# A change to a kernel

A Trainium2 kernel in Tile. Each change is traced through the code before it is run; then its result is given, and at the end why.

## The inputs

From the reference program:

~~~python
kernel_name = 'mk_flamingo_gated_d2_seqx_r2_a54e1a'
~~~

The reference program's inputs, by name, type and shape:

~~~text
x: float32 [8, 224, 512]
ctx_1024: float32 [8, 750, 512]
mask_BxSxS2_bf1: bool [8, 224, 750]
g_xattn: float32 [2]
g_ffn: float32 [2]
L0_xattn_Wq: float32 [512, 512]
L0_xattn_Wk: float32 [512, 512]
L0_xattn_Wv: float32 [512, 512]
L0_xattn_Wo: float32 [512, 512]
L0_ffn_w1: float32 [2048, 512]
L0_ffn_conv_w: float32 [2048, 1, 3]
L0_ffn_conv_b: float32 [2048]
L0_ffn_w2: float32 [512, 2048]
L1_xattn_Wq: float32 [512, 512]
L1_xattn_Wkv: float32 [512, 1024]
L1_xattn_Wo: float32 [512, 512]
L1_ffn_w_gate: float32 [1408, 512]
L1_ffn_w_up: float32 [1408, 512]
L1_ffn_w_down: float32 [512, 1408]
~~~

## The kernel

This version passes the check below. Parts that the changes do not touch are left out, as marked.

~~~python
from contextlib import ExitStack
import concourse.bass as bass
import concourse.tile as tile
from concourse import mybir
from concourse.masks import make_identity
F32 = mybir.dt.float32
BF16 = mybir.dt.bfloat16
U8 = mybir.dt.uint8
I32 = mybir.dt.int32
AF = mybir.ActivationFunctionType
ALU = mybir.AluOpType
AX = mybir.AxisListType
B, S, D = 8, 224, 512
M = 750
TP = 112
TF = 128
NF = B * S // TF
NT = S // TP
KC = D // 128
MH = M // 2
CP = 125
NKT = M // CP
HID0 = 2048
NC0 = HID0 // 128
HID1 = 1408
NC1 = HID1 // 128
CW = 352
QW = 704
BLK = 16
EPS = 1e-5
ROUND = 12582912.0
EXPONENT = 0x7F800000
STEP = 1.5 * 2.0**22
DOWN = 1.0 - 2.0**-23
MASKED = 3.0e38
class Net:
    def __init__(self, ctx, tc, t, out):
        self.ctx, self.tc, self.nc, self.t, self.out = ctx, tc, tc.nc, t, out
        self.flip = 0
    def pool(self, stack, name, bufs=1, side=None, space=None):
        kw = {}
        if side is not None:
            kw["side"] = side
        if space is not None:
            kw["space"] = space
        return stack.enter_context(self.tc.tile_pool(name=name, bufs=bufs, **kw))
    def ps(self, tag, shape, dtype=F32):
        pool, bufs = (self.psum, {"m": 2, "t": 1}[tag]) if tag in "mt" else self.core[tag]
        return pool.tile(shape, dtype, tag=tag, name=f"ps_{tag}", bufs=bufs)
    def psum_pool(self, stack, **tags):
        pool = self.pool(stack, "core", space=bass.MemoryType.PSUM)
        self.core = {tag: (pool, bufs) for tag, bufs in tags.items()}
    def evac(self, dst, src):
        self.flip ^= 1
        if self.flip:
            self.nc.scalar.copy(dst, src)
        else:
            self.nc.vector.tensor_copy(dst, src)
    def setup(self):
        nc, t = self.nc, self.t
        c = self.pool(self.ctx, "const", side="left")
        self.small = self.pool(self.ctx, "small", bufs=4, side="left")
        self.psum = self.pool(self.ctx, "psum", space=bass.MemoryType.PSUM)
        self.ident = c.tile([128, 128], F32, name="ident")
        make_identity(nc, self.ident)
        self.ident16 = c.tile([128, 128], BF16, name="ident16")
        nc.vector.tensor_copy(self.ident16, self.ident)
        self.pick = [c.tile([128, KC, CP], BF16, name=f"pick{n}") for n in range(2)]
        self.spread_r = c.tile([128, KC, 128], BF16, name="spread")
        for g in range(KC):
            for heads, pick in zip((16, 8), self.pick):
                one = c.tile([128, 1], F32, name="one", bufs=2)
                rows = self.ident.rearrange("p (h r) -> p h r", h=heads // KC)
                nc.vector.tensor_reduce(one, rows[:, :, 3 * g : 3 * g + 3], AX.XY, ALU.add)
                nc.vector.tensor_copy(pick[:, g, :], one.to_broadcast([128, CP]))
            own = c.tile([128, 2], F32, name="own", bufs=2)
            rows = self.ident.rearrange("p (h r) -> p h r", h=2)
            nc.vector.tensor_reduce(own, rows[:, :, 12 + 3 * g : 15 + 3 * g], AX.X, ALU.add)
            nc.vector.tensor_copy(
                self.spread_r[:, g, :].rearrange("p (h r) -> p h r", h=2),
                own.unsqueeze(2).to_broadcast([128, 2, 64]),
            )
        self.stat = [
            [c.tile([TP, NT, 128], BF16, name=f"stat{layer}_{n}") for n in range(2)]
# ... lines 85 to 88 left out
        self.ones = c.tile([128, 128], F32, name="ones")
        nc.gpsimd.memset(self.ones, 1.0)
        self.neghalf = c.tile([128, NT], F32, name="neghalf")
        nc.gpsimd.memset(self.neghalf, -0.5)
        graw = c.tile([128, 4], F32, name="graw")
        nc.sync.dma_start(out=graw, in_=t["gates"])
        self.gate = c.tile([128, 4], F32, name="gate")
        nc.scalar.activation(self.gate, graw, AF.Tanh)
        self.cw = c.tile([128, NC0, 3], F32, name="cw")
        self.cb = c.tile([128, NC0], F32, name="cb")
# ... lines 99 to 101 left out
        self.mid = [dram.tile([S, D], F32, name=f"mid{b}") for b in range(B)]
        self.last = dram.tile([B * S, D], F32, name="last")
        self.wd = dram.tile([128, NC1, D], F32, name="wd_quantized")
        self.xp = self.pool(self.ctx, "x", side="left")
    def load_x(self, src):
        x = self.xp.tile([TP, NT, D], F32, name="x", bufs=3)
        self.nc.sync.dma_start(out=x, in_=src.rearrange("(t p) d -> p t d", p=TP))
        return x
    def store_x(self, dst, x):
        self.nc.sync.dma_start(out=dst.rearrange("(t p) d -> p t d", p=TP), in_=x)
    def norm_stats(self, x):
        nc = self.nc
        mv = self.small.tile([TP, NT, 2], F32, name="mv")
        for i in range(NT):
            st = self.small.tile([TP, 6], F32, name="st")
            nc.vector.bn_stats(st, x[:, i, :])
            nc.vector.bn_aggr(mv[:, i, :], st)
        ve = self.small.tile([TP, NT], F32, name="ve")
        nc.vector.tensor_scalar(ve, mv[:, :, 1], EPS, None, ALU.add)
        rstd = self.small.tile([TP, NT], F32, name="rstd")
        nc.gpsimd.tensor_tensor(rstd, ve, self.neghalf[:TP], ALU.pow)
        return mv, rstd
    def normed(self, pool, x, i, mv, rstd):
        xn = pool.tile([TP, D], F32, name="xn")
        self.nc.vector.tensor_scalar(
            xn, x[:, i, :], mv[:, i, 0:1], rstd[:, i : i + 1], ALU.subtract, ALU.mult
        )
        return xn
    def transposed(self, dst, src, i):
        nc = self.nc
        half = src.dtype == BF16
        pt = self.ps("t", [128, KC, TP], BF16 if half else F32)
        ident = self.ident16 if half else self.ident
        for k in range(KC):
            nc.tensor.transpose(pt[:, k, :], src[:, k * 128 : (k + 1) * 128], ident[:TP, :TP])
        nc.scalar.copy(dst[:, :, i * TP : (i + 1) * TP], pt)
    def diagonals(self, cols):
        diags = []
        for col in cols:
            diags.append(self.small.tile([TP, TP], F32, name="diag", bufs=2))
            self.nc.vector.tensor_scalar(diags[-1], self.ident[:TP, :TP], col, None, ALU.mult)
        return diags
    def spread(self, dst, diags):
        nc = self.nc
        pb = self.ps("t", [128, S])
        for i, diag in enumerate(diags):
            nc.tensor.matmul(
                pb[:, i * TP : (i + 1) * TP], lhsT=self.ones[:TP, :], rhs=diag, start=True, stop=True
            )
        nc.scalar.copy(dst, pb)
    def pin(self):
        last = {}
        for ins in list(self.nc.cur_bb.bb.instructions):
            if ins.engine not in (
                mybir.EngineType.PE,
                mybir.EngineType.DVE,
                mybir.EngineType.Activation,
            ):
                continue
            if ins.engine in last:
                self.tc.add_manual_dep(
                    ins,
                    last[ins.engine].name,
                    mybir.DependencyInfo(
                        mybir.DependencyClass.NoSync, mybir.DependencyReason.DATA
                    ),
                    reason="traced order",
                )
            last[ins.engine] = ins
    def piece(self, queues):
# ... lines 172 to 182 left out
        return None
    def fill(self, us, *queues):
        while self.owed < us and self.piece(queues) is not None:
            pass
        self.owed = max(self.owed - us, 0)
    def pace(self, us, *queues):
        while self.behind < us and self.piece(queues) is not None:
            if self.apart:
                break
    def finish(self, queue):
        while self.piece([queue]) is not None:
            pass
        self.owed = 0
    def weight(self, name, ap):
        w = self.wpool.tile([128, KC, D], F32, name=name)
        self.nc.sync.dma_start(out=w, in_=ap.rearrange("(k p) e -> p k e", p=128))
        self.w[name] = w
    def load_ctx(self, n, c):
        ctx_b = self.t["ctx"][n % B].rearrange("(k p) m -> p k m", p=128)
        cx = self.att.tile([128, KC, MH], F32, name="cx", bufs=2)
        self.nc.sync.dma_start(out=cx, in_=ctx_b[:, :, c * MH : (c + 1) * MH])
        self.jobs.setdefault(n, {"b": n % B, "cx": []})["cx"].append(cx)
    def load_rest(self, n):
        b, job = n % B, self.jobs[n]
        job["x"] = self.load_x(self.t["x"][b] if n < B else self.mid[b])
        if n >= B:
            job["raw"] = self.load_masks(b)
    def keys(self, n, c, g):
        nc, job = self.nc, self.jobs[n]
        if "kT" not in job:
            job["kT"] = [
                self.att.tile([128, M], F32, name="kT", bufs=2 * KC) for _ in range(KC)
# ... lines 215 to 228 left out
    def queries(self, n):
        nc, pool, job = self.nc, self.att, self.jobs[n]
# ... lines 231 to 233 left out
        xnT = pool.tile([128, KC, S], F32, name="xnT")
# ... lines 235 to 239 left out
        qT = job["qT"] = pool.tile([128, KC, S], F32, name="qT", bufs=2)
        for g0 in range(0, KC, 2):
# ... lines 242 to 255 left out
    def keys_queries(self, n):
        q = self.queries(n)
        for c in range(2):
            for g in range(KC):
                yield from self.keys(n, c, g)
                if (c, g) in ((0, 0), (0, 1), (0, 3), (1, 0), (1, 1)):
                    yield next(q)
                if (c, g) == (1, 2):
                    yield from q
    def values(self, n):
        nc, job = self.nc, self.jobs[n]
        v = job["v"] = []
        for j in range(NKT):
            v.append(self.att.tile([CP, D], F32, name="v", bufs=NKT))
            c, at = divmod(j * CP, MH)
            pv = self.ps("m", [CP, D])
            for k in range(KC):
                nc.tensor.matmul(
                    pv,
                    lhsT=job["cx"][c][:, k, at : at + CP],
                    rhs=self.w["wv"][:, k, :],
                    start=k == 0,
                    stop=k == KC - 1,
                )
                if k < KC - 1:
                    yield 0.86, 0
            self.copy(v[j], pv)
            if n + 1 < 2 * B:
                if j % (NKT // 2) == NKT // 2 - 1:
                    self.load_ctx(n + 1, c)
                if j == NKT // 2 - 1:
                    self.load_rest(n + 1)
            yield 0.86, 0
    def project_out(self, n):
        nc, job = self.nc, self.jobs[n]
        x, aT = job["x"], job["aT"]
        for i in range(NT):
            po = self.ps("m", [TP, D])
            for g in range(KC):
                nc.tensor.matmul(
                    po,
                    lhsT=aT[:, g, i * TP : (i + 1) * TP],
                    rhs=self.w["wo"][:, g, :],
                    start=g == 0,
                    stop=g == KC - 1,
                )
                if g < KC - 1:
                    yield 0.86, 0
            xi = x[:, i, :]
            gcol = n // B
            nc.vector.scalar_tensor_tensor(
                xi, po, self.gate[:TP, gcol : gcol + 1], xi, ALU.mult, ALU.add
            )
            yield 0.86, 0.9
        if n >= B:
            b = job["b"]
            self.store_x(self.last[b * S : (b + 1) * S, :], x)
    def stat_rows(self, n, val):
        nc, pool = self.nc, self.att
        per, some = val.shape[2:]
        st = self.stat[n // B][n % 2]
        rows = st.rearrange("p t (h r) -> p t h r", h=per)[:, :, :, : 3 * some]
        rows = rows.rearrange("p t h (n c) -> p t h n c", c=3)
        left = val
        for part in range(3):
            piece = rows[:, :, :, :, part]
            nc.vector.tensor_copy(piece, left)
            if part < 2:
                rest = pool.tile([TP, NT, per, some], F32, name="rest", bufs=2)
# ... lines 325 to 327 left out
        def transposed():
            pt = self.ps("t", [128, NT, TP], BF16)
            for i in range(NT):
                nc.tensor.transpose(pt[:, i, :], st[:, i, :], self.ident16[:TP, :TP])
            sT = pool.tile([128, S], BF16, name="sT", bufs=2)
            nc.vector.tensor_copy(sT, pt.rearrange("p t q -> p (t q)"))
            return sT
        return transposed
    def weights_minus_max(self, heads, pick, sT, start):
        nc = self.nc
        for score, r, g, _, _ in heads:
            nc.tensor.matmul(
                score,
                lhsT=pick[r, g, :],
                rhs=sT[r, :].unsqueeze(1).to_broadcast([r.stop - r.start, 2, S]),
                start=start,
                stop=False,
            )
        for j in range(2):
            for score, r, _, q, k in heads:
                nc.tensor.matmul(
                    score[:, j * S : (j + 1) * S],
                    lhsT=k[r, j * CP : (j + 1) * CP],
                    rhs=q[r, :],
                    start=False,
                    stop=j == 1,
                )
    def attention16(self, n, early, late, beside):
        nc, pool, job = self.nc, self.att, self.jobs[n]
        kT, qT = job["kT"], job["qT"]
        rows = [slice(h * 32, (h + 1) * 32) for h in range(4)]
        part = pool.tile([TP, NT, KC, 4, 2], F32, name="part")
# ... lines 360 to 362 left out
                    sc = self.ps("quad", [TP, 4, 512])
# ... lines 364 to 380 left out
        val = pool.tile([TP, NT, KC, 4], F32, name="val")
# ... lines 382 to 391 left out
        sT = transposed()
        self.fill(0.7, late)
        self.behind = 0
        aT = job["aT"] = pool.tile([128, KC, S], F32, name="aT")
        for g in range(KC):
            pa = self.ps("pa", [128, 2, S])
            for j0 in range(0, NKT, 2):
                pw = self.ps("quad", [CP, 4, 512])
# ... lines 400 to 404 left out
                p = pool.tile([CP, 4, 2 * S], F32, name="p", bufs=2)
# ... lines 406 to 422 left out
            inv = pool.tile([128, 2, S], F32, name="inv")
# ... lines 424 to 427 left out
    def load_masks(self, b):
        nc, t = self.nc, self.t
        raws = []
        for i in range(NT):
            raws.append(self.att.tile([TP, M], U8, name="mraw", bufs=2))
            nc.sync.dma_start(out=raws[i], in_=t["mask"][b, i * TP : (i + 1) * TP, :])
        rawT = self.att.tile([CP, NKT, S], U8, name="mrawT")
        nc.sync.dma_start(out=rawT, in_=t["maskT"][b].rearrange("(j p) q -> p j q", p=CP))
        return raws, rawT
    def masks(self, raws, rawT):
        nc = self.nc
        masks = []
        for raw in raws:
            mb = self.att.tile([TP, 2, MH], BF16, name="mbias", bufs=2)
            nc.gpsimd.tensor_scalar(
                mb.rearrange("p c k -> p (c k)"), raw, -1.0, MASKED, ALU.add, ALU.mult
            )
            masks.append(mb)
        maskT = self.att.tile([CP, NKT, S], BF16, name="maskT")
        nc.gpsimd.tensor_scalar(maskT, rawT, -1.0, MASKED, ALU.add, ALU.mult)
        return masks, maskT
    def attention8(self, n, early, late, beside):
        self.copy = self.nc.vector.tensor_copy
        nc, pool, job = self.nc, self.att, self.jobs[n]
        kT, qT = job["kT"], job["qT"]
        rows = [slice(h * 64, (h + 1) * 64) for h in range(2)]
        masks, maskT = self.masks(*job["raw"])
        val = pool.tile([TP, NT, 2, 2, KC], F32, name="val8")
        total = pool.tile([TP, NT, 2, KC], F32, name="total")
        for g in range(KC):
            for i in range(NT):
                sc = self.ps("quad", [TP, 4, 512])
                for c in range(2):
                    for h, r in enumerate(rows):
                        nc.tensor.matmul(
                            sc[:, 2 * h + c, :MH],
                            lhsT=qT[r, g, i * TP : (i + 1) * TP],
                            rhs=kT[g][r, c * MH : (c + 1) * MH],
                            start=True,
                            stop=True,
                        )
                for h in range(2):
                    src = sc[:, 2 * h : 2 * h + 2, :MH]
                    mx = self.small.tile([TP, 1], F32, name="mx")
                    nc.vector.tensor_tensor_reduce(
                        out=src,
                        in0=src,
                        in1=masks[i],
                        scale=1.0,
                        scalar=-MASKED,
                        op0=ALU.add,
                        op1=ALU.max,
                        accum_out=mx,
                    )
                    nm = val[:, i, h, 0, g : g + 1]
                    nc.vector.tensor_scalar(nm, mx, -1.0e38, -1.0, ALU.max, ALU.mult)
                    nc.scalar.activation(
                        src, src, AF.Exp, bias=nm, accum_out=total[:, i, h, g : g + 1]
                    )
                self.fill(4.9, early, late)
                if g > 1 if n <= B + 1 else g < 2 and n == 2 * B - 1:
                    self.behind = 0
                    self.pace(0.1, beside)
        nc.vector.reciprocal(val[:, :, :, 1, :], total)
        transposed = self.stat_rows(n, val.rearrange("p t h w g -> p t h (w g)"))
        self.finish(early)
        self.copy = nc.scalar.copy
        self.fill(4.0, late)
        sT = transposed()
        self.fill(0.7, late)
        self.behind = -3.5 if n > B + 1 else 0
        aT = job["aT"] = pool.tile([128, KC, S], F32, name="aT")
        for g0 in range(0, KC, 2):
            heads = [(g, h, rows[h]) for g in (g0, g0 + 1) for h in range(2)]
            pi = self.ps("t", [128, 2, S])
            for g in range(g0, g0 + 2):
                nc.tensor.matmul(
                    pi[:, g - g0, :], lhsT=self.spread_r[:, g, :], rhs=sT, start=True, stop=True
                )
            inv = pool.tile([128, 2, S], F32, name="inv")
            nc.vector.tensor_copy(inv, pi)
            pa = self.ps("pa", [128, 2, S])
            for j0 in range(0, NKT, 2):
                pw = self.ps("quad", [CP, 4, 512])
                for at in range(4):
                    nc.tensor.matmul(
                        pw[:, at, : 2 * S],
                        lhsT=self.ident16[:CP, :CP],
                        rhs=maskT[:, j0 : j0 + 2, :],
                        start=True,
                        stop=False,
                    )
                self.weights_minus_max(
                    [
                        (pw[:, at, : 2 * S], r, g, qT[:, g, :], kT[g][:, j0 * CP : (j0 + 2) * CP])
                        for at, (g, h, r) in enumerate(heads)
                    ],
                    self.pick[1], sT, False,
                )
                p = pool.tile([CP, 4, 2 * S], F32, name="p", bufs=2)
                nc.scalar.activation(p, pw[:, :, : 2 * S], AF.Exp)
                if self.behind > 0:
                    self.behind = max(self.behind - 6.5, 0)
                if n < 2 * B - 1:
                    self.pace(3.0 if n == B else 1.0, beside)
                self.fill({B: 4.5, 2 * B - 1: 4.7}.get(n, 2.3), late)
                self.pace(6.0 if n == B else 1.0, beside)
                for j in (j0, j0 + 1):
                    for at, (g, h, r) in enumerate(heads):
                        col = g * 128 + h * 64
                        nc.tensor.matmul(
                            pa[r, g - g0, :],
                            lhsT=job["v"][j][:, col : col + 64],
                            rhs=p[:, at, (j - j0) * S : (j - j0 + 1) * S],
                            start=j == 0 and g == g0,
                            stop=j == NKT - 1 and g > g0,
                        )
            nc.vector.tensor_tensor(aT[:, g0 : g0 + 2, :], pa, inv, ALU.mult)
        self.finish(late)
    def ternary(self, stage, dst, src):
        nc = self.nc
        part = self.small.tile([128, 8], F32, name="part", bufs=2)
        pieces = []
        for i in range(8):
            pieces.append(stage.tile([128, HID0 // 2], F32, name="wst", bufs=8))
            nc.sync.dma_start(out=pieces[i], in_=src(i))
        for i in range(8):
            nc.vector.tensor_reduce(
                part[:, i : i + 1], pieces[i], AX.X, ALU.add, apply_absolute_value=True
            )
            yield 0, 1.2
        psum = self.ps("t", [128, 8])
        nc.tensor.matmul(psum, lhsT=self.ones, rhs=part, start=True, stop=True)
        tot = self.small.tile([128, 1], F32, name="wtot", bufs=2)
        nc.vector.tensor_reduce(tot, psum, AX.X, ALU.add)
        mean = stage.tile([128, 1], F32, name="wmean", bufs=2)
        nc.vector.tensor_scalar(mean, tot, 1.0 / (D * HID0), 1e-5, ALU.mult, ALU.max)
        inv = self.small.tile([128, 1], F32, name="winv", bufs=2)
        nc.vector.reciprocal(inv, mean)
        for i in range(8):
            ch = pieces[i]
            nc.vector.tensor_scalar(ch, ch, inv, 1.0, ALU.mult, ALU.min)
            nc.vector.tensor_scalar(ch, ch, -1.0, ROUND, ALU.max, ALU.add)
            nc.vector.tensor_scalar(dst(i), ch, ROUND, None, ALU.subtract)
            yield 0, 1.9
        return mean
    def ffn0_weights(self, pool, stage):
        t = self.t
        self.w1 = pool.tile([128, KC, HID0], BF16, name="w1")
        self.w2 = pool.tile([128, NC0, D], BF16, name="w2")
        w2 = self.w2.rearrange("p (i c) e -> p i (c e)", c=4)
        def piece(i):
            return i // 2, slice(i % 2 * (HID0 // 2), (i % 2 + 1) * (HID0 // 2))
        def at(m, i):
            r, cols = piece(i)
            return m[:, r, cols]
        def src(m, i):
            r, cols = piece(i)
            return t[m][r * 128 : (r + 1) * 128, cols]
# ... lines 587 to 589 left out
        self.worth1 = pool.tile([128, 1], F32, name="worth1")
        nc.vector.tensor_scalar(self.worth1, m1, 1.0 / 127.0, None, ALU.mult)
        self.worth2 = pool.tile([128, 1], F32, name="worth2")
# ... lines 593 to 595 left out
    def ffn0_setup(self, pool):
        self.hp = [pool.tile([128, 2, S + 2], F32, name=f"hp{i}") for i in range(2)]
        for h in self.hp:
            self.nc.gpsimd.memset(h, 0.0)
    def row_scales(self, most, least, worth):
        nc = self.nc
        mc = self.small.tile([TP, 1], F32, name="mc")
        nc.vector.tensor_scalar(mc, most, least, None, ALU.max)
        rc = self.small.tile([TP, 1], F32, name="rc")
        nc.vector.reciprocal(rc, mc)
        up = self.small.tile([TP, 1], F32, name="up")
        nc.vector.tensor_scalar(up, rc, 127.0, None, ALU.mult)
        down = self.small.tile([TP, 1], F32, name="down", bufs=6)
        nc.vector.tensor_tensor(down, mc, worth[:TP], ALU.mult)
        return up, down
    def ffn0(self, pool, n):
        nc, job = self.nc, self.jobs[n]
# ... lines 613 to 615 left out
        xqT = pool.tile([128, KC, S], BF16, name="xqT")
        downs, xqs = [], []
        for i in range(NT):
            xn = self.normed(pool, x, i, mv, rstd)
            most = self.small.tile([TP, 1], F32, name="most")
# ... lines 621 to 624 left out
            xqs.append(pool.tile([TP, D], BF16, name="xq", bufs=2))
# ... lines 626 to 632 left out
        bc = pool.tile([128, S], F32, name="bc")
# ... lines 634 to 636 left out
        hs = job["hs"] = pool.tile([128, NC0, S], F32, name="hs")
        mx = pool.tile([128, 2, S], F32, name="hmx")
        top = mx[:, 0, :]
        ys = {}
        def product(g):
# ... lines 642 to 654 left out
            y = ys[g] = pool.tile([128, 2, S], F32, name="y", bufs=3)
# ... lines 656 to 664 left out
        def taps(g):
            hp, y = self.hp[g % len(self.hp)], ys[g]
            for c in range(2):
                for tap, at in ((0, 0), (2, 2)):
                    nc.vector.scalar_tensor_tensor(
                        y[:, c, :],
                        hp[:, c, at : at + S],
                        self.cw[:, 2 * g + c, tap : tap + 1],
                        y[:, c, :],
                        ALU.mult,
                        ALU.add,
                    )
# ... lines 677 to 711 left out
        most = [self.small.tile([TP, 1], F32, name="most") for _ in range(NT)]
# ... lines 713 to 722 left out
        uc = pool.tile([128, S], F32, name="bc")
# ... lines 724 to 728 left out
        for c in range(0, NC0, 4):
# ... lines 730 to 733 left out
            nc.vector.tensor_scalar(
                hq[:, part, :S], hs[:, part, :], ROUND, -ROUND, ALU.add, ALU.add
            )
            yield 0, 1.7
    def ffn0_out(self, n, banks="t"):
        nc, job = self.nc, self.jobs[n]
        x, hq = job["x"], job["hq"]
        for i in range(NT):
            po = self.ps(banks[i % len(banks)], [TP, D])
            for c in range(NC0):
                nc.tensor.matmul(
                    po,
                    lhsT=hq[:, c, i * TP : (i + 1) * TP],
# ... lines 747 to 749 left out
                )
                if c % 4 == 3 and c < NC0 - 1:
                    yield 0.86, 0
            xi = x[:, i, :]
            nc.vector.scalar_tensor_tensor(xi, po, job["downs"][i], xi, ALU.mult, ALU.add)
            yield 0.86, 0.9
        self.store_x(self.mid[job["b"]], x)
    def fp4(self, pool, dst, src, n, bufs=1):
        nc = self.nc
        rows, nb = src.shape[0], n // BLK
        def new(name, width):
            most = D if n <= D else QW
            full = most * width // n
            return pool.tile([rows, full], F32, name=f"{name}{most}", bufs=bufs)[:, :width]
        def blocks(ap):
            return ap.rearrange("p (b k) -> p b k", k=BLK)
        def wide(ap):
            return ap.unsqueeze(2).to_broadcast([rows, nb, BLK])
        most, scale, inv = (new(f"q_{x}", nb) for x in ("most", "scale", "inv"))
        nc.vector.tensor_reduce(most, blocks(src), AX.X, ALU.max, apply_absolute_value=True)
        nc.vector.tensor_scalar(scale, most, 1.0 / 6.0, 1e-12, ALU.mult, ALU.max)
        nc.vector.reciprocal(inv, scale)
        a, e = new("q_a", n), new("q_e", n)
        nc.vector.scalar_tensor_tensor(
            blocks(a), blocks(src), DOWN, wide(inv), ALU.mult, ALU.mult
        )
        nc.vector.tensor_scalar(
            e.bitcast(I32), a.bitcast(I32), EXPONENT, None, ALU.bitwise_and
        )
        nc.vector.tensor_scalar(e, e, 1.0, STEP, ALU.max, ALU.mult)
        nc.vector.tensor_tensor(a, a, e, ALU.add)
        nc.vector.tensor_tensor(a, a, e, ALU.subtract)
        nc.gpsimd.tensor_tensor(blocks(dst), blocks(a), wide(scale), ALU.mult)
    def fp4_weights(self, work, puts):
        nc = self.nc
        pieces = [
            (put, src, r, c0, min(D, n_cols - c0))
            for put, src, n_rows, n_cols in puts
            for r in range(n_rows // 128)
            for c0 in range(0, n_cols, D)
        ]
        def load(n):
            _, src, r, c0, width = pieces[n]
            raw = work.tile([128, D], F32, name="wraw", bufs=2)[:, :width]
            nc.sync.dma_start(out=raw, in_=src[r * 128 : (r + 1) * 128, c0 : c0 + width])
            return raw
        def transposed(n, q):
            put, _, r, c0, width = pieces[n]
            nk = width // 128
            pt = self.ps("t", [128, nk, 128])
            for k in range(nk):
                nc.tensor.transpose(pt[:, k, :], q[:, k * 128 : (k + 1) * 128], self.ident)
            put(pt, c0 // 128, r)
        raw = load(0)
        for n in range(len(pieces)):
            ahead = load(n + 1) if n + 1 < len(pieces) else None
            q = work.tile([128, D], F32, name="wq4", bufs=2)[:, : pieces[n][-1]]
            self.fp4(work, q, raw, pieces[n][-1])
            yield 0, 4.0
            if n:
                transposed(n - 1, before)
                yield 0.45, 0
            raw, before = ahead, q
        transposed(len(pieces) - 1, q)
    def kept(self, dst):
        def put(pt, k, r):
            self.evac(dst[:, k : k + pt.shape[1], r * 128 : (r + 1) * 128], pt)
        return put
    def sent(self, work, dst):
        def put(pt, k, r):
            nk = pt.shape[1]
            some = work.tile([128, 4, 128], F32, name="wsome", bufs=2)
            self.evac(some[:, :nk, :], pt)
            self.nc.sync.dma_start(
                out=dst[:, k : k + nk, r * 128 : (r + 1) * 128], in_=some[:, :nk, :]
            )
        return put
    def ffn1_in(self, work, f, x, xn, xqT, bufs):
        nc = self.nc
        nc.sync.dma_start(out=x, in_=self.last[f * TF : (f + 1) * TF, :])
        st = self.small.tile([TF, 6], F32, name="st1")
        nc.vector.bn_stats(st, x)
        mv = self.small.tile([TF, 2], F32, name="mv1")
        nc.vector.bn_aggr(mv, st)
        ve = self.small.tile([TF, 1], F32, name="ve1")
        nc.vector.tensor_scalar(ve, mv[:, 1:2], EPS, None, ALU.add)
        rstd = self.small.tile([TF, 1], F32, name="rstd1")
        nc.gpsimd.tensor_tensor(rstd, ve, self.neghalf[:, 0:1], ALU.pow)
        yield 0, 1.2
        nc.vector.tensor_scalar(xn, x, mv[:, 0:1], rstd, ALU.subtract, ALU.mult)
        self.fp4(work, xn, xn, D, bufs)
        yield 0, 5.0
        pt = self.ps("t", [128, KC, TF])
        for k in range(KC):
            nc.tensor.transpose(pt[:, k, :], xn[:, k * 128 : (k + 1) * 128], self.ident)
        self.evac(xqT, pt)
        yield 0.45, 0
    def ffn1_hidden(self, xqT, h, gate, banks):
        nc = self.nc
        for c0 in range(0, HID1, CW):
            pg, pu = banks()
            for ps, wt in ((pg, self.wg), (pu, self.wu)):
                for k in range(KC):
                    nc.tensor.matmul(
                        ps[:, :CW],
                        lhsT=xqT[:, k, :],
                        rhs=wt[:, k, c0 : c0 + CW],
                        start=k == 0,
                        stop=k == KC - 1,
                    )
                    if ps is pg or k < KC - 1:
                        yield 0.6, 0
            th = gate()
            nc.scalar.activation(th, pg[:, :CW], AF.Tanh, scale=0.5)
            nc.vector.scalar_tensor_tensor(th, th, 1.0, pg[:, :CW], ALU.add, ALU.mult)
            nc.vector.scalar_tensor_tensor(
                h[:, c0 : c0 + CW], th, 0.5, pu[:, :CW], ALU.mult, ALU.mult
            )
            yield 0.6, 1.2
    def ffn1_out(self, pool, f, x, h, wd):
        nc = self.nc
        hqT = pool.tile([128, NC1, TF], F32, name="hqT", bufs=2)
        for k0 in range(0, NC1, 4):
            nk = min(4, NC1 - k0)
            pt = self.ps("th", [128, nk, TF])
            for k in range(k0, k0 + nk):
                nc.tensor.transpose(pt[:, k - k0, :], h[:, k * 128 : (k + 1) * 128], self.ident)
            self.evac(hqT[:, k0 : k0 + nk, :], pt)
        po = self.ps("m", [TF, D])
        for k in range(NC1):
            nc.tensor.matmul(
                po, lhsT=hqT[:, k, :], rhs=wd[:, k, :], start=k == 0, stop=k == NC1 - 1
            )
        y = pool.tile([TF, D], F32, name="yout", bufs=2)
        nc.vector.scalar_tensor_tensor(y, po, self.gate[:, 3:4], x, ALU.mult, ALU.add)
        nc.sync.dma_start(out=self.out[f * TF : (f + 1) * TF, :], in_=y)
    def ffn1_first(self, work):
        some = self.wpool.tile([128, KC, D], F32, name="wk")
        flat = self.wpool.tile([128, KC * D], F32, name="wq")
        self.head = {
            "x": [some[:, i, :] for i in range(3)],
            "xn": some[:, 3, :],
            "h": [flat[:, :HID1]],
            "xqT": flat[:, HID1 : HID1 + D].rearrange("p (k t) -> p k t", k=KC),
        }
        h = self.head
        yield from self.ffn1_in(work, 0, h["x"][0], h["xn"], h["xqT"], 1)
    def ffn1_head(self, work, beside):
        h = self.head
        flat = self.wpool.tile([128, KC * D], F32, name="wv")
        h["h"].append(flat[:, :HID1])
        def quantized(h):
            for c0 in range(0, HID1, D):
                part = h[:, c0 : min(c0 + D, HID1)]
                self.fp4(work, part, part, part.shape[1])
                yield 0, 4.0
        for f in range(2):
            ahead = self.ffn1_in(work, f + 1, h["x"][f + 1], h["xn"], h["xqT"], 1)
            for i, cost in enumerate(
                self.ffn1_hidden(
                    h["xqT"],
                    h["h"][f],
                    lambda: flat[:, HID1 : HID1 + CW],
                    lambda: [self.ps("m", [TF, CW]) for _ in range(2)],
                )
            ):
                yield cost
                if i % 8 == 7 and i < 16:
                    yield next(ahead)
            yield from ahead
            if f == 0:
                beside.append(quantized(h["h"][f]))
    def ffn1(self, pool, wd):
        def quantized(h):
            for c0 in range(0, HID1, QW):
                self.fp4(pool, h[:, c0 : c0 + QW], h[:, c0 : c0 + QW], QW, bufs=2)
        def banks():
            ps = self.ps("big", [TF, 2, 512])
            return ps[:, 0, :], ps[:, 1, :]
        x, h, xqT = self.head["x"], self.head["h"], self.head["xqT"]
        waiting = [(0, x[0], h[0]), (1, x[1], h[1])]
        x = x[2]
        quantized(h[1])
        for f in range(2, NF):
            h = pool.tile([TF, HID1], F32, name="h", bufs=3)
            for _ in self.ffn1_hidden(
                xqT, h, lambda: pool.tile([TF, CW], F32, name="gth", bufs=2), banks
            ):
                pass
            waiting.append((f, x, h))
            if f + 1 < NF:
                x = pool.tile([TF, D], F32, name="xf", bufs=5)
                xn = pool.tile([TF, D], F32, name="xn1", bufs=2)
                xqT = pool.tile([128, KC, TF], F32, name="xqT1", bufs=2)
                for _ in self.ffn1_in(pool, f + 1, x, xn, xqT, 2):
                    pass
            quantized(h)
            self.ffn1_out(pool, *waiting.pop(0), wd)
        for tile_ in waiting:
            self.ffn1_out(pool, *tile_, wd)
    def run(self):
        t = self.t
        self.setup()
        self.owed, self.behind, self.jobs, self.w = 0, 0, {}, {}
        self.copy = self.nc.scalar.copy
        right, w0 = ExitStack(), ExitStack()
        self.wpool = self.pool(self.ctx, "attw", side="right")
        self.att = self.pool(right, "att", side="right")
        self.psum_pool(right, quad=1, pa=1)
        w0pool = self.pool(w0, "ffn0w", side="left")
        stage_stack = ExitStack()
        sources = (
            {"wk": t["L0_Wk"], "wq": t["L0_Wq"], "wv": t["L0_Wv"], "wo": t["L0_Wo"]},
# ... lines 963 to 973 left out
        for name in ("wq", "wv", "wo"):
            self.weight(name, sources[0][name])
        beside = [self.ffn0_weights(w0pool, self.pool(stage_stack, "stage", side="left"))]
        self.finish([self.keys(0, 0, g) for g in range(KC)] + [self.queries(0), self.keys(0, 1, 0)])
        prep = ExitStack()
        def last_weights():
            w0.close()
            w1pool = self.pool(self.ctx, "ffn1w", side="left")
            self.wg = w1pool.tile([128, KC, HID1], F32, name="wg")
            self.wu = w1pool.tile([128, KC, HID1], F32, name="wu")
            self.ppool = self.pool(prep, "prep", side="left")
            yield from self.fp4_weights(
                self.ppool,
                (
                    (self.kept(self.wg), t["w_gate"], HID1, D),
                    (self.kept(self.wu), t["w_up"], HID1, D),
                    (self.sent(self.ppool, self.wd), t["w_down"], D, HID1),
                ),
            )
        for n in range(2 * B):
            early, late = [self.values(n)], []
            if n == 0:
                early = [self.keys(0, 1, g) for g in range(1, KC)] + early
            if n:
                early.insert(0, self.project_out(n - 1))
            if 2 <= n <= B:
                early.insert(0, self.ffn0_out(n - 2, ("t", "pa")))
            if n + 1 == B:
                self.weight("wk", sources[1]["wk"])
                self.weight("wq", sources[1]["wq"])
            if n == B:
                self.weight("wv", sources[1]["wv"])
            if n == 1:
                stage_stack.close()
                f0pool = self.pool(w0, "ffn0", side="left")
                self.ffn0_setup(f0pool)
            if 1 <= n <= B:
                beside.append(self.ffn0(f0pool, n - 1))
            if n == B:
                beside += [self.ffn0_out(B - 1), last_weights()]
            if n + 1 < 2 * B:
                late.append(self.keys_queries(n + 1))
            else:
                beside.insert(0, self.ffn1_first(self.ppool))
                late.append(self.ffn1_head(self.ppool, beside))
            (self.attention16 if n < B else self.attention8)(n, early, late, beside)
            if n == B:
                self.weight("wo", sources[1]["wo"])
            if n < B:
                self.finish(beside)
        self.finish(beside)
        self.finish([self.project_out(2 * B - 1)])
        self.pin()
        prep.close()
        right.close()
        with ExitStack() as last:
            self.psum_pool(last, big=2, th=1)
            wdpool = self.pool(last, "ffn1d", side="left")
            wd = wdpool.tile([128, NC1, D], F32, name="wd")
            self.nc.sync.dma_start(out=wd, in_=self.wd)
            self.ffn1(self.pool(last, "ffn1", side="right"), wd)
def kernel(
    x,
# ... lines 1037 to 1054 left out
):
# ... lines 1056 to 1058 left out
    def laid(a):
        return np.ascontiguousarray(a)
# ... lines 1061 to 1086 left out
    t = {
        name: nc.dram_tensor(
# ... lines 1089 to 1092 left out
    out = nc.dram_tensor("out_0", (B * S, D), F32, kind="ExternalOutput").ap()
# ... lines 1094 to 1098 left out
~~~

## The check

Each version is built for the chip and then run in the instruction-level simulator with its race detector on. The run must end, and the outputs must be finite and agree with the reference within bounds. A version can fail by a data race, a semaphore race, a deadlock, NaN or inf, wrong values, a read of memory that it has not written, or a refusal by the build. The simulator fills memory that was never written with NaN and refuses most reads of bytes that still belong to an earlier tile. Tile gives a tile its slot at its first write; tiles of one tag take their slots in the order in which the code first writes them, while other ready work may be reordered; a deadlock over slots is found when the kernel is built.

## Change 1, to the kernel above

~~~diff
--- before.py
+++ after.py
@@ -49,7 +49,7 @@
         return pool.tile(shape, dtype, tag=tag, name=f"ps_{tag}", bufs=bufs)
     def psum_pool(self, stack, **tags):
         pool = self.pool(stack, "core", space=bass.MemoryType.PSUM)
-        self.core = {tag: (pool, bufs) for tag, bufs in tags.items()}
+        self.core.update({tag: (pool, bufs) for tag, bufs in tags.items()})
     def evac(self, dst, src):
         self.flip ^= 1
         if self.flip:
@@ -61,6 +61,7 @@
         c = self.pool(self.ctx, "const", side="left")
         self.small = self.pool(self.ctx, "small", bufs=4, side="left")
         self.psum = self.pool(self.ctx, "psum", space=bass.MemoryType.PSUM)
+        self.core = {}
         self.ident = c.tile([128, 128], F32, name="ident")
         make_identity(nc, self.ident)
         self.ident16 = c.tile([128, 128], BF16, name="ident16")
@@ -456,18 +457,18 @@
         total = pool.tile([TP, NT, 2, KC], F32, name="total")
         for g in range(KC):
             for i in range(NT):
-                sc = self.ps("quad", [TP, 4, 512])
+                sc = [self.ps("half", [TP, 2, 512]) for _ in rows]
                 for c in range(2):
                     for h, r in enumerate(rows):
                         nc.tensor.matmul(
-                            sc[:, 2 * h + c, :MH],
+                            sc[h][:, c, :MH],
                             lhsT=qT[r, g, i * TP : (i + 1) * TP],
                             rhs=kT[g][r, c * MH : (c + 1) * MH],
                             start=True,
                             stop=True,
                         )
                 for h in range(2):
-                    src = sc[:, 2 * h : 2 * h + 2, :MH]
+                    src = sc[h][:, :, :MH]
                     mx = self.small.tile([TP, 1], F32, name="mx")
                     nc.vector.tensor_tensor_reduce(
                         out=src,
@@ -484,8 +485,8 @@
                     nc.scalar.activation(
                         src, src, AF.Exp, bias=nm, accum_out=total[:, i, h, g : g + 1]
                     )
-                self.fill(4.9, early, late)
-                if g > 1 if n <= B + 1 else g < 2 and n == 2 * B - 1:
+                self.fill(3.85, early, late)
+                if n > B + 1 or g > 1:
                     self.behind = 0
                     self.pace(0.1, beside)
         nc.vector.reciprocal(val[:, :, :, 1, :], total)
@@ -495,54 +496,67 @@
         self.fill(4.0, late)
         sT = transposed()
         self.fill(0.7, late)
-        self.behind = -3.5 if n > B + 1 else 0
+        self.behind = 0
         aT = job["aT"] = pool.tile([128, KC, S], F32, name="aT")
-        for g0 in range(0, KC, 2):
-            heads = [(g, h, rows[h]) for g in (g0, g0 + 1) for h in range(2)]
-            pi = self.ps("t", [128, 2, S])
-            for g in range(g0, g0 + 2):
-                nc.tensor.matmul(
-                    pi[:, g - g0, :], lhsT=self.spread_r[:, g, :], rhs=sT, start=True, stop=True
+        before = None
+        def values(g, j0, p, pa, inv):
+            for j in (j0, j0 + 1):
+                for h, r in enumerate(rows):
+                    col = g * 128 + h * 64
+                    nc.tensor.matmul(
+                        pa[r, g % 2, :],
+                        lhsT=job["v"][j][:, col : col + 64],
+                        rhs=p[:, h, (j - j0) * S : (j - j0 + 1) * S],
+                        start=j == 0,
+                        stop=j == NKT - 1,
+                    )
+            if g % 2 and j0 + 2 == NKT:
+                nc.vector.tensor_tensor(aT[:, g - 1 : g + 1, :], pa, inv, ALU.mult)
+        for g in range(KC):
+            for j0 in range(0, NKT, 2):
+                pw = self.ps("half", [CP, 2, 512])
+                k = kT[g][:, j0 * CP : (j0 + 2) * CP]
+                self.weights_minus_max(
+                    [(pw[:, h, : 2 * S], r, g, qT[:, g, :], k) for h, r in enumerate(rows)],
+                    self.pick[1], sT, True,
                 )
-            inv = pool.tile([128, 2, S], F32, name="inv")
-            nc.vector.tensor_copy(inv, pi)
-            pa = self.ps("pa", [128, 2, S])
-            for j0 in range(0, NKT, 2):
-                pw = self.ps("quad", [CP, 4, 512])
-                for at in range(4):
-                    nc.tensor.matmul(
-                        pw[:, at, : 2 * S],
-                        lhsT=self.ident16[:CP, :CP],
-                        rhs=maskT[:, j0 : j0 + 2, :],
-                        start=True,
-                        stop=False,
-                    )
-                self.weights_minus_max(
-                    [
-                        (pw[:, at, : 2 * S], r, g, qT[:, g, :], kT[g][:, j0 * CP : (j0 + 2) * CP])
-                        for at, (g, h, r) in enumerate(heads)
-                    ],
-                    self.pick[1], sT, False,
+                both = pw[:, :, : 2 * S]
+                nc.vector.tensor_tensor(
+                    both.rearrange("p h (j q) -> p h j q", j=2),
+                    both.rearrange("p h (j q) -> p h j q", j=2),
+                    maskT[:, j0 : j0 + 2, :].unsqueeze(1).to_broadcast([CP, 2, 2, S]),
+                    ALU.add,
                 )
-                p = pool.tile([CP, 4, 2 * S], F32, name="p", bufs=2)
-                nc.scalar.activation(p, pw[:, :, : 2 * S], AF.Exp)
-                if self.behind > 0:
-                    self.behind = max(self.behind - 6.5, 0)
-                if n < 2 * B - 1:
-                    self.pace(3.0 if n == B else 1.0, beside)
-                self.fill({B: 4.5, 2 * B - 1: 4.7}.get(n, 2.3), late)
-                self.pace(6.0 if n == B else 1.0, beside)
-                for j in (j0, j0 + 1):
-                    for at, (g, h, r) in enumerate(heads):
-                        col = g * 128 + h * 64
+                p = pool.tile([CP, 4, 2 * S], F32, name="p", bufs=2)[:, :2, :]
+                nc.scalar.activation(p, both, AF.Exp)
+                if n <= B + 1:
+                    self.behind = max(self.behind - 3.2, 0)
+                    self.pace(1.5, beside)
+                elif n < 2 * B - 1:
+                    self.behind = 0
+                    self.pace(0.1, beside)
+                self.fill({B: 2.3, 2 * B - 1: 2.4}.get(n, 1.5), late)
+                if n == 2 * B - 1:
+                    self.behind = 0
+                    self.pace(0.1, beside)
+                if before is not None:
+                    values(*before)
+                if g % 2 == 0 and j0 == 0:
+                    pi = self.ps("t", [128, 2, S])
+                    for k in range(2):
                         nc.tensor.matmul(
-                            pa[r, g - g0, :],
-                            lhsT=job["v"][j][:, col : col + 64],
-                            rhs=p[:, at, (j - j0) * S : (j - j0 + 1) * S],
-                            start=j == 0 and g == g0,
-                            stop=j == NKT - 1 and g > g0,
+                            pi[:, k, :],
+                            lhsT=self.spread_r[:, g + k, :],
+                            rhs=sT,
+                            start=True,
+                            stop=True,
                         )
-            nc.vector.tensor_tensor(aT[:, g0 : g0 + 2, :], pa, inv, ALU.mult)
+                    inv = pool.tile([128, 2, S], F32, name="inv")
+                    nc.vector.tensor_copy(inv, pi)
+                    pa = self.ps("pa", [128, 2, S])
+                before = g, j0, p, pa, inv
+        self.fill(2.0, late)
+        values(*before)
         self.finish(late)
     def ternary(self, stage, dst, src):
         nc = self.nc
@@ -754,10 +768,15 @@
             nc.vector.scalar_tensor_tensor(xi, po, job["downs"][i], xi, ALU.mult, ALU.add)
             yield 0.86, 0.9
         self.store_x(self.mid[job["b"]], x)
-    def fp4(self, pool, dst, src, n, bufs=1):
+    def fp4(self, *args):
+        for _ in self.fp4_steps(*args):
+            pass
+    def fp4_steps(self, pool, dst, src, n, bufs=1):
         nc = self.nc
         rows, nb = src.shape[0], n // BLK
         def new(name, width):
+            if isinstance(pool, dict):
+                return pool[name]
             most = D if n <= D else QW
             full = most * width // n
             return pool.tile([rows, full], F32, name=f"{name}{most}", bufs=bufs)[:, :width]
@@ -769,6 +788,7 @@
         nc.vector.tensor_reduce(most, blocks(src), AX.X, ALU.max, apply_absolute_value=True)
         nc.vector.tensor_scalar(scale, most, 1.0 / 6.0, 1e-12, ALU.mult, ALU.max)
         nc.vector.reciprocal(inv, scale)
+        yield 0, 1.0
         a, e = new("q_a", n), new("q_e", n)
         nc.vector.scalar_tensor_tensor(
             blocks(a), blocks(src), DOWN, wide(inv), ALU.mult, ALU.mult
@@ -776,10 +796,12 @@
         nc.vector.tensor_scalar(
             e.bitcast(I32), a.bitcast(I32), EXPONENT, None, ALU.bitwise_and
         )
+        yield 0, 1.1
         nc.vector.tensor_scalar(e, e, 1.0, STEP, ALU.max, ALU.mult)
         nc.vector.tensor_tensor(a, a, e, ALU.add)
         nc.vector.tensor_tensor(a, a, e, ALU.subtract)
         nc.gpsimd.tensor_tensor(blocks(dst), blocks(a), wide(scale), ALU.mult)
+        yield 0, 1.6
     def fp4_weights(self, work, puts):
         nc = self.nc
         pieces = [
@@ -804,8 +826,7 @@
         for n in range(len(pieces)):
             ahead = load(n + 1) if n + 1 < len(pieces) else None
             q = work.tile([128, D], F32, name="wq4", bufs=2)[:, : pieces[n][-1]]
-            self.fp4(work, q, raw, pieces[n][-1])
-            yield 0, 4.0
+            yield from self.fp4_steps(work, q, raw, pieces[n][-1])
             if n:
                 transposed(n - 1, before)
                 yield 0.45, 0
@@ -837,8 +858,8 @@
         nc.gpsimd.tensor_tensor(rstd, ve, self.neghalf[:, 0:1], ALU.pow)
         yield 0, 1.2
         nc.vector.tensor_scalar(xn, x, mv[:, 0:1], rstd, ALU.subtract, ALU.mult)
-        self.fp4(work, xn, xn, D, bufs)
-        yield 0, 5.0
+        yield 0, 0.6
+        yield from self.fp4_steps(work, xn, xn, D, bufs)
         pt = self.ps("t", [128, KC, TF])
         for k in range(KC):
             nc.tensor.transpose(pt[:, k, :], xn[:, k * 128 : (k + 1) * 128], self.ident)
@@ -883,7 +904,7 @@
         y = pool.tile([TF, D], F32, name="yout", bufs=2)
         nc.vector.scalar_tensor_tensor(y, po, self.gate[:, 3:4], x, ALU.mult, ALU.add)
         nc.sync.dma_start(out=self.out[f * TF : (f + 1) * TF, :], in_=y)
-    def ffn1_first(self, work):
+    def ffn1_first(self):
         some = self.wpool.tile([128, KC, D], F32, name="wk")
         flat = self.wpool.tile([128, KC * D], F32, name="wq")
         self.head = {
@@ -893,18 +914,27 @@
             "xqT": flat[:, HID1 : HID1 + D].rearrange("p (k t) -> p k t", k=KC),
         }
         h = self.head
+        work = {"q_a": h["x"][2], "q_e": flat[:, HID1 : HID1 + D]}
+        for i, name in enumerate(("q_most", "q_scale", "q_inv")):
+            at = HID1 + D + i * (D // BLK)
+            work[name] = flat[:, at : at + D // BLK]
         yield from self.ffn1_in(work, 0, h["x"][0], h["xn"], h["xqT"], 1)
     def ffn1_head(self, work, beside):
         h = self.head
         flat = self.wpool.tile([128, KC * D], F32, name="wv")
         h["h"].append(flat[:, :HID1])
+        room = self.att.tile([128, KC, MH], F32, name="cx", bufs=2)
+        room = room.rearrange("p k m -> p (k m)")
+        at, there = 0, {}
+        for name, width in (("a", D), ("e", D), ("most", D // BLK), ("scale", D // BLK), ("inv", D // BLK)):
+            there[f"q_{name}"] = room[:, at : at + width]
+            at += width
         def quantized(h):
             for c0 in range(0, HID1, D):
                 part = h[:, c0 : min(c0 + D, HID1)]
-                self.fp4(work, part, part, part.shape[1])
-                yield 0, 4.0
+                yield from self.fp4_steps(work, part, part, part.shape[1])
         for f in range(2):
-            ahead = self.ffn1_in(work, f + 1, h["x"][f + 1], h["xn"], h["xqT"], 1)
+            ahead = self.ffn1_in(there, f + 1, h["x"][f + 1], h["xn"], h["xqT"], 1)
             for i, cost in enumerate(
                 self.ffn1_hidden(
                     h["xqT"],
@@ -914,7 +944,7 @@
                 )
             ):
                 yield cost
-                if i % 8 == 7 and i < 16:
+                if i % 5 == 2 and i < 25:
                     yield next(ahead)
             yield from ahead
             if f == 0:
@@ -922,7 +952,7 @@
     def ffn1(self, pool, wd):
         def quantized(h):
             for c0 in range(0, HID1, QW):
-                self.fp4(pool, h[:, c0 : c0 + QW], h[:, c0 : c0 + QW], QW, bufs=2)
+                self.fp4(pool, h[:, c0 : c0 + QW], h[:, c0 : c0 + QW], QW, 2)
         def banks():
             ps = self.ps("big", [TF, 2, 512])
             return ps[:, 0, :], ps[:, 1, :]
@@ -955,7 +985,9 @@
         right, w0 = ExitStack(), ExitStack()
         self.wpool = self.pool(self.ctx, "attw", side="right")
         self.att = self.pool(right, "att", side="right")
-        self.psum_pool(right, quad=1, pa=1)
+        self.psum_pool(right, pa=1)
+        banks = ExitStack()
+        self.psum_pool(banks, quad=1)
         w0pool = self.pool(w0, "ffn0w", side="left")
         stage_stack = ExitStack()
         sources = (
@@ -1003,6 +1035,8 @@
                 self.weight("wq", sources[1]["wq"])
             if n == B:
                 self.weight("wv", sources[1]["wv"])
+                banks.close()
+                self.psum_pool(banks, half=2)
             if n == 1:
                 stage_stack.close()
                 f0pool = self.pool(w0, "ffn0", side="left")
@@ -1014,7 +1048,7 @@
             if n + 1 < 2 * B:
                 late.append(self.keys_queries(n + 1))
             else:
-                beside.insert(0, self.ffn1_first(self.ppool))
+                beside.insert(0, self.ffn1_first())
                 late.append(self.ffn1_head(self.ppool, beside))
             (self.attention16 if n < B else self.attention8)(n, early, late, beside)
             if n == B:
@@ -1025,6 +1059,7 @@
         self.finish([self.project_out(2 * B - 1)])
         self.pin()
         prep.close()
+        banks.close()
         right.close()
         with ExitStack() as last:
             self.psum_pool(last, big=2, th=1)
~~~

### Trace

1. Hunks in order.
- `psum_pool` now updates `self.core`, and `setup` creates `self.core = {}`.
- `attention8` scores go from one four-bank "quad" to two two-bank "half" tiles. The fill is 3.85, and pacing happens on every trip for n > 9.
- The second phase goes one g at a time over "half". The mask is added by VectorE in PSUM, and `values` runs one trip late. `pi`, `inv` and `pa` are made after the first trip of an even g.
- `fp4` becomes the generator `fp4_steps`, which may take its scratch from a dict.
- `ffn1_first` and `ffn1_head` take scratch from `wk`, `wq` and a "cx" tile; `ahead` advances at i%5==2.
- `run` opens `quad` on the stack `banks`, swaps it for `half=2` at n == B, and closes `banks` before `right`.

2. PSUM banks. "m" 2 and "t" 1 make 3. `pa` is 2*224*4 = 1792 B, one bank. `quad` is 4 banks and two "half" tiles of 2*2048 B are also 4, so 8 in both periods. At the end `big` takes 4 and `th` 1, with 3 in `psum`: 8 again. `pa` is opened before `banks`, and `banks.close()` comes before `right.close()`, so the pools close in stack order. Every printed "quad" request is in `attention16`, which last runs at n = 7. The bank that `product` asks for is left out.

3. Scores. Does `sc[h][:, c, :MH]` stay in one bank? 375*4 = 1500 B, c picks the bank. The two heads read rows 0-63 and 64-127 and write different tiles, so row tiles never share a bank. `src` is [112, 2, 375], as `masks[i]` is. Closed.

4. Start flags of `pw`. With the mask matmul removed, `weights_minus_max(..., True)` must open each group. For each h it writes all 448 columns of its own bank with `start=start`; j=0 and j=1 then add 224 columns each with `start=False`. Everything added to has been written. Heads are in separate banks, so neither start clears the other's bits.

5. The mask add. `both` split by j is [125, 2, 2, 224], and the mask is `maskT[:, j0 : j0 + 2, :]` repeated over h with the same shape. One PSUM input and one SBUF input is within the Trainium skill's limit of one PSUM tensor input on VectorE, and the output is fp32. Key order agrees: column j*224+q of the score is key block j0+j, and so is the mask's. For a fully masked row nm is 1e38, and 1e38 - 3e38 is finite, as before the change. Other scores go to about -3e38, inside fp32. Exp gives 0.

6. `pa` flags. Now `start=j == 0` for every g. At g=1, j=0 this clears the bits of the whole bank on the quadrants of r, the g=0 columns included. Would g=0 lose a sum? The Trainium skill states that first_mm clears bits, not data, and that matmuls write in issue order. All six j of g=0 are traced before `values(1, 0, ...)`, so g=0 adds nothing afterwards. The two h use disjoint quadrants.

7. The deferred `values`. Trip (0,0): `before` is None; `pi`, `inv` and `pa` are made; `before` is set. Trip (0,2): p is the second slot, then `values(0,0)`. Trip (0,4): p takes the first slot back after `values(0,0)`, already traced. Trip (2,0): `values(1,4,...)` runs first, with the multiply reading `pa` and `inv`, and only then come the new `inv` and `pa`. After the loop, `values(3,4,...)` multiplies into `aT[:, 2:4]`. One slot each for `inv` and `pa` suffices.

8. `fp4_steps` now stops midway. Can two users share the single-slot scratch of `ppool`? `last_weights` and `quantized(h[0])` are both in `beside`, in that order. `ffn1_first`, inserted in front of a half-done `last_weights`, uses its dict, and `ahead` uses `there`. Hence no overlap on those tags, given that a queue is served from its front (`piece` is partly left out).

9. Bounds of the borrowed scratch. `flat` has 2048 columns: 1408+512+3*32 = 2016 fits. `q_e` shares columns with `xqT`, but its last read feeds `a`, before the transposes that fill `xqT`; both are one tile, so Tile orders them. `q_a` is x[2], loaded only at f = 2. `room` has 4*375 = 1500 columns, and 2*512+96 = 1120 are used. The dict is used only with width 512.

10. Could `ahead` overwrite `xqT` while the hidden matmuls still read it? `ffn1_hidden` yields 4*8 = 32 times; the advances come at i = 2, 7, 12, 17, 22, five of them. `ffn1_in` yields after statistics, after normalising and three times in `fp4_steps`: five, stopping before the transposes. `yield from ahead` writes `xqT` after the last matmul is traced.

11. Does `ffn1_head` start at n = 15 before `ffn1_first` has finished, or before `values(15)` has stopped using `cx` and `wv`? Early is 8 pieces of `project_out` and 24 of `values`, 32*0.86 = 27.52. Seven fills of 3.85 give 26.95, which needs 32 pieces. Thus late begins in the eighth fill. Seven paces precede it, each taking at least one piece when there is one; `ffn1_first` has 6 yields, the sixth after `xqT`. The `cx` reads and the `wv` reads are all traced by then. PE cost charged by a beside piece would only delay late further.

12. `wg` and `wu` must be written before that. The transpose of piece 21 comes in piece 3+21*4+3+1 = 91 of `last_weights`. For n = 10 to 14 each attention paces 8+12 = 20 times, 100 in all, beyond what n = 8 and 9 supply. That covers it provided `ffn0(7)` and `ffn0_out(7)` mostly end by n = 9, which depends partly on unprinted costs.

13. Slot of "t". `ffn0_out(7)` keeps `po` in the single "t" slot over yields, while `pi` and the `transposed` of sT also take "t". Under `pin`, a `pi` traced in the middle of that accumulation would wait on later PE work. The old code had the same pairing at other points; the guard `self.apart` and the costs are set in left-out lines of `piece`. The early `ffn0_out(6)` is 6.88 against 4*3.85 = 15.4 before the first pace at n = 8, so that one is clear. The former stays open as a possible deadlock, not shown by printed lines.

14. Weighing. Banks, flags, shapes, deferred reads and borrowed scratch all close. The riskiest access is the matmul read of `xqT` by `ffn1_head`, closed by the seven calls of `self.pace(0.1, beside)` ahead of the eighth fill. What remains is the schedule over "t", a deadlock if it fails, and step 12's proviso on `wg` and `wu`. The forecast is a pass.

Verdict before the run: it passes the check (chance of passing: 75 in 100).

### Result

The version passed the check.

## Why change 1 passed

A near version deadlocked:

~~~text
DeadlockException: Deadlock detected!
Tile mrawT_8642 (needed by I-8643, InstDMACopy from kernel.py::436) is waiting for a slot of tag 'mrawT' (without tag= or offset=, a tile's tag is its name) of pool 'att' (bufs=1); all of that tag's slots are held by mrawT_7995.
Tile maskT_8526 (needed by I-8527, InstTensorScalarPtr from kernel.py::448) is waiting for a slot of tag 'maskT' (without tag= or offset=, a tile's tag is its name) of pool 'att' (bufs=1); all of that tag's slots are held by maskT_7788.
[cut]
~~~

From that version to this one (the hunks that bear on the fault; 6 others are left out):

~~~diff
--- before.py
+++ after.py
@@ -514,12 +514,4 @@
                 nc.vector.tensor_tensor(aT[:, g - 1 : g + 1, :], pa, inv, ALU.mult)
         for g in range(KC):
-            if g % 2 == 0:
-                pi = self.ps("t", [128, 2, S])
-                for k in range(2):
-                    nc.tensor.matmul(
-                        pi[:, k, :], lhsT=self.spread_r[:, g + k, :], rhs=sT, start=True, stop=True
-                    )
-                invs = pool.tile([128, 2, S], F32, name="inv")
-                nc.vector.tensor_copy(invs, pi)
             for j0 in range(0, NKT, 2):
                 pw = self.ps("half", [CP, 2, 512])
@@ -551,5 +543,16 @@
                     values(*before)
                 if g % 2 == 0 and j0 == 0:
-                    pa, inv = self.ps("pa", [128, 2, S]), invs
+                    pi = self.ps("t", [128, 2, S])
+                    for k in range(2):
+                        nc.tensor.matmul(
+                            pi[:, k, :],
+                            lhsT=self.spread_r[:, g + k, :],
+                            rhs=sT,
+                            start=True,
+                            stop=True,
+                        )
+                    inv = pool.tile([128, 2, S], F32, name="inv")
+                    nc.vector.tensor_copy(inv, pi)
+                    pa = self.ps("pa", [128, 2, S])
                 before = g, j0, p, pa, inv
         self.fill(2.0, late)
~~~

The place most easily broken is the one-slot tag "inv" across the deferred trip. At trip (2,0), `values(*before)` still runs `nc.vector.tensor_tensor(aT[:, g - 1 : g + 1, :], pa, inv, ALU.mult)` for g = 1. Here `inv = pool.tile([128, 2, S], F32, name="inv")` and `nc.vector.tensor_copy(inv, pi)` come after that call, so the old tile's last reader is traced before the new tile's first write.

The near version traced `nc.vector.tensor_copy(invs, pi)` at the top of g = 2. That copy needed the only "inv" slot, held until the multiply. `pin` keeps VectorE in traced order, so the multiply waited behind the copy: a cycle, found while building. The rule (slot at first write, released after the last access) is the stated Tile rule; the order comes from the code's `pin`.

The message is cut and names only likely victims. `maskT_8526` waits for `maskT_7788`, whose readers in g = 2 and 3 cannot run; `mrawT_8642` waits behind the next `masks`. The ids alternate over three consecutive n, so the stuck one is at most 13, likely 8. The 6 left-out hunks are not printed; the printed ones alone remove this cycle. Whether the others cure a later deadlock is not shown.

On a chip. No chip run of this version is shown, and a pass in the simulator leaves that open.

The trace in hindsight. The forecast was right. Step 7 decided it: "`values(1,4,...)` runs first", then the new `inv` and `pa`, which is exactly the order the near version lacked. Step 13 is false in one count: "4*3.85 = 15.4 before the first pace at n = 8". The fill of trip g = 2, i = 0 also precedes that pace, so it is 5*3.85 = 19.25; 6.88 still clears. The other totals recount: 2016 and 1120 columns, 32 pieces, piece 91, 100 paces. Steps 8, 11, 12 and 13 rested on the left-out lines of `piece`, step 12 also on unprinted costs. The pass settles step 13's doubt over the "t" slot, and step 12's over the weights, for this schedule.

To carry over. When a loop's last read is deferred into the next trip and the engine order is pinned, check that each one-slot tile's next first write is traced after the deferred read. A write hoisted above it on the same engine closes a cycle.
